# A change to a kernel

A Trainium2 kernel in raw Bass. Each change is traced through the code before it is run; then its result is given, and at the end why.

## The inputs

From the reference program:

~~~python
kernel_name = 'mk_xattn_ffn_d1_seqx_r8_d8a6bd'
~~~

The reference program's inputs, by name, type and shape:

~~~text
x: float32 [4, 512, 128]
ctx_1024: float32 [4, 154, 128]
mask_SxS2_ik0: int32 [512, 154]
L0_xattn_Wq: float32 [128, 128]
L0_xattn_bq: float32 [128]
L0_xattn_Wk: float32 [128, 128]
L0_xattn_bk: float32 [128]
L0_xattn_Wv: float32 [128, 128]
L0_xattn_bv: float32 [128]
L0_xattn_Wo: float32 [128, 128]
L0_xattn_bo: float32 [128]
L0_ffn_Wg: float32 [128, 16]
L0_ffn_W1: float32 [16, 128, 256]
L0_ffn_b1: float32 [16, 256]
L0_ffn_W11: float32 [16, 128, 256]
L0_ffn_b11: float32 [16, 256]
L0_ffn_W2: float32 [16, 256, 128]
L0_ffn_b2: float32 [16, 128]
L0_ffn_Ws1: float32 [128, 512]
L0_ffn_bs1: float32 [512]
L0_ffn_Ws11: float32 [128, 512]
L0_ffn_bs11: float32 [512]
L0_ffn_Ws2: float32 [512, 128]
L0_ffn_bs2: float32 [128]
~~~

## The kernel

This version passes the check below. Parts that the changes do not touch are left out, as marked.

~~~python
from contextlib import ExitStack
import concourse.bass as bass
from concourse import mybir
ALU = mybir.AluOpType
ACT = mybir.ActivationFunctionType
AX = mybir.AxisListType
F32 = mybir.dt.float32
F32R = mybir.dt.float32r
BF16 = mybir.dt.bfloat16
I32 = mybir.dt.int32
U32 = mybir.dt.uint32
P = 128
B, S, D = 4, 512, 128
NH, DK = 16, 8
SK = 154
SKP = 160
NG, HG = 4, 4
NE, H = 16, 256
NX = 18
NT = B * S // P
QT = S // P
TOK = B * S
EPS = 1e-5
MASKED = -float(2 ** 100)
BIG = 1e30
TILES = 2 * TOK // P + NE
SLOTS = TILES * P
XW = D + 2
TB = 8
NB = 3 * NE
C_ID = 0
C_MQ = 128
C_MK = 129
C_SELM = 130
C_SELO = 134
C_EPS = 138
C_DESC = 139
C_UP = 155
C_T128 = 283
C_LT = 299
C_TILE = 555
C_SPARE = C_TILE + TILES
C_DEST = C_SPARE + TILES
C_QUAD = C_DEST + 2 * NT
C_PART = C_QUAD + HG
C_EXP = C_PART + 3
C_END = C_EXP + NE
V_BQ, V_BK, V_B1, V_B11, V_BS2 = 0, 4, 8, 44, 80
V_END = 81
NPRE = 14
CW = SKP + P
BW = 2 * H + D
WE = 2 * H + 2 * D
RP = 10
LAG = 4
class Chain:
    def __init__(self, eng, sem):
        self.eng, self.sem, self.base, self.i, self.per, self.k = eng, sem, 0, 0, 0, 0
# ... lines 59 to 67 left out
def reach(eng, sem, i, per, k):
    if isinstance(i, int) and i * per + k <= 0:
        return
    eng.wait_ge(sem, i * per + k)
def first_of(i):
    return isinstance(i, int) and i == 0
def apart(eng, passed):
    eng.sem_inc(passed, 1)
def build(nc, x, ctx_t, wq, wk, wv, wo, mask_q, mask_k, mask_kl, bias_cols, bv_rows, bo_rows, wg, b_rows,
          w_ffn, consts, out):
    stack = ExitStack()
    with stack:
        def sb(name, shape, dt=F32):
            return stack.enter_context(nc.sbuf_tensor(name, shape, dt))
        def sem(name):
            return stack.enter_context(nc.semaphore(name))
        slot_dram = nc.dram_tensor("slot_rows", (SLOTS, XW), F32, kind="Internal").ap()
        result_dram = nc.dram_tensor("result_rows", (2 * TOK + SLOTS, D), F32, kind="Internal").ap()
        cst = sb("cst", [P, C_END])
        vec = sb("vec", [P, V_END])
        xs = sb("xs", [P, NT, D])
        x_hi, x_lo = sb("x_hi", [P, TOK], F32R), sb("x_lo", [P, TOK], F32R)
        bn, mv = sb("bn", [P, NT, 6]), sb("mv", [P, NT, 2])
        std, rstd, nmr = sb("std", [P, NT]), sb("rstd", [P, NT]), sb("nmr", [P, NT])
        zero = sb("zero", [P, XW])
        wg_s, wg_hi, wg_lo = sb("wg_s", [P, NE]), sb("wg_hi", [P, NE], F32R), sb("wg_lo", [P, NE], F32R)
        w_raw = sb("w_raw", [P, 2, WE])
        up_b, one_b = sb("up_b", [P, P], BF16), sb("one_b", [P, P], BF16)
        attention = ExitStack()
        def sa(name, shape, dt=F32):
            return attention.enter_context(nc.sbuf_tensor(name, shape, dt))
# ... lines 99 to 105 left out
        mbq, mbk = sa("mbq", [P, NG]), sa("mbk", [P, NG])
# ... lines 107 to 109 left out
        def ss(name, shape, dt=F32):
            return setup.enter_context(nc.sbuf_tensor(name, shape, dt))
# ... lines 112 to 116 left out
        xn = ss("xn", [P, NT, D])
        setup.close()
        c_hi, c_lo = sa("c_hi", [P, CW], F32R), sa("c_lo", [P, CW], F32R)
        k_part, k_stack = sa("k_part", [P, NG, SKP], F32R), sa("k_stack", [P, NG, SKP])
        ks, ksl = sa("ks", [P, NH, SKP], F32R), sa("ksl", [P, NG, HG, 32], F32R)
        v_all = sa("v_all", [P, 2, D])
        q_part, qs = sa("q_part", [P, 2, S], F32R), sa("qs", [P, NG, S], F32R)
        pf = sa("pf", [P, RP, S])
        o_s = sa("o_s", [P, S])
        rinv = sa("rinv", [P, QT, HG])
        on, on_t = sa("on", [P, QT, D]), sa("on_t", [P, S])
        attention.close()
        w = sb("w", [P, NX, 2, WE], F32R)
        xr = [sb(f"xr{k}", [P, NT, XW]) for k in range(2)]
        lg, top, one1, one2 = (sb(n, [P, NT, NE]) for n in ("lg", "top", "one1", "one2"))
        m1, m2, mi, g1, g2, ex = (sb(n, [P, NT]) for n in ("m1", "m2", "mi", "g1", "g2", "ex"))
        sel = sb("sel", [P, NT, NE], BF16)
        count, tiles, first_tile, end_tile = (sb(n, [P, NE]) for n in ("count", "tiles", "first_tile", "end_tile"))
# ... lines 135 to 142 left out
        def sh(name, shape, dt=F32):
            return shared.enter_context(nc.sbuf_tensor(name, shape, dt))
# ... lines 145 to 153 left out
        ps = stack.enter_context(nc.psum_tensor("ps", [P, 8, 512], F32))
        Q_, M_, KS_, ST_, O_, T_ = 0, 1, 2, 4, 6, 7
        CNT_, RANK_, AB_ = 2, 3, 4
        TX_, E_, TH_, Y_ = 0, 2, 4, 6
        (ld_x, ld_c, ld_w, ld_m, ld_ctx, ld_b, zeroed, dve_step, pool_passed, act_passed, dve_passed, pe_passed,
         cleared, consts_done, ln_var, ln_std, xn_done, xt_done, xhi_done, xlo_done, ctx_hi_done, ctx_split, k_mm,
         k_part_done, k_stack_done, ks_done, ksl_done, v_mm, v_done, rinv_done, vx_done, vl_done, q_mm,
         q_part_done, qs_done, smax_mm, max_done, mt_mm, qmax_done, st_mm, exp_done, pv_mm, os_done, ot_mm,
         on_done, ont_mm, ont_done, x1_mm, x1_done, w_split, b_step, lg_mm, ex_in, ex_done, copied, sel_done,
         rank_mm, slots_done, sent, tile_known, a_mm, b_mm, silu_done, h_done, hhi_done, hlo_done, w2_mm, yt_done,
         ytt_mm, x2_done, tx_mm, xghi_done, xglo_done, meta_done, e_mm, esilu_done, eh_done, th_mm, ehi_done,
         elo_done, ey_mm, yo_done, out_done, stored) = (sem(n) for n in (
            "ld_x ld_c ld_w ld_m ld_ctx ld_b zeroed dve_step pool_passed act_passed dve_passed pe_passed cleared "
            "consts_done ln_var ln_std xn_done xt_done xhi_done xlo_done ctx_hi_done ctx_split k_mm k_part_done "
            "k_stack_done ks_done ksl_done v_mm v_done rinv_done vx_done vl_done q_mm q_part_done qs_done smax_mm "
            "max_done mt_mm qmax_done st_mm exp_done pv_mm os_done ot_mm on_done ont_mm ont_done x1_mm x1_done "
            "w_split b_step lg_mm ex_in ex_done copied sel_done rank_mm slots_done sent tile_known a_mm b_mm "
            "silu_done h_done hhi_done hlo_done w2_mm yt_done ytt_mm x2_done tx_mm xghi_done xglo_done meta_done "
            "e_mm esilu_done eh_done th_mm ehi_done elo_done ey_mm yo_done out_done stored").split())
        ld_f = [sem(f"ld_f{par}") for par in range(2)]
# ... lines 174 to 176 left out
        ident = cst[:, C_ID:C_ID + P]
        block = stack.enter_context(nc.Block())
        @block.sync
        def _(sp):
            sp.dma_start(xs[:, :, :], x).then_inc(ld_x, 16)
            sp.dma_start(cst[:, :], consts).then_inc(ld_c, 16)
            sp.dma_start(vec[:, :], bias_cols).then_inc(ld_c, 16)
            for dst, src in ((wk_raw, wk), (wv_raw, wv), (wq_raw, wq), (bor, bo_rows), (wg_s, wg), (wo_s, wo),
                             (bvr, bv_rows)):
                sp.dma_start(dst[:, :], src).then_inc(ld_w, 16)
            sp.dma_start(mq_raw[:, :, :], mask_q).then_inc(ld_m, 16)
            sp.dma_start(mk_raw[:, :], mask_k).then_inc(ld_m, 16)
            sp.dma_start(mkl_raw[:, :], mask_kl).then_inc(ld_m, 16)
            sp.dma_start(ctx_s[:, :, :], ctx_t).then_inc(ld_ctx, 16)
            for e in range(2):
                sp.dma_start(w_raw[:, e, :], w_ffn[e, :, :]).then_inc(ld_f[e], 16)
            sp.wait_ge(cleared, 1)
            sp.dma_start(slot_dram.rearrange("(p s) n -> p s n", p=P),
                         zero[:, :].unsqueeze(1).to_broadcast([P, TILES, XW])).then_inc(zeroed, 16)
            with sp.Fori(1, NX // 2) as i:
                for par in range(2):
                    sp.wait_ge(w_split, i * 4 + (2 * par - 2))
                    sp.dma_start(w_raw[:, par, :],
                                 w_ffn[bass.ds(i * 2 + par, 1), :, :].rearrange("a p n -> (a p) n")).then_inc(ld_f[par], 16)
            sp.wait_ge(x1_done, B)
            sp.dma_start(b_raw[:, :], b_rows).then_inc(ld_b, 16)
            rows = slot_dram.rearrange("(g j p) n -> g p j n", p=P, j=4)
            sp.wait_ge(sent, 2 * NT * 16)
            sp.wait_ge(x2_done, B)
            for par in range(2):
                sp.dma_start(xg[:, par, :, :], rows[par]).then_inc(ld_g[par], 16)
            with sp.Fori(1, TILES // TB) as i:
                for par in range(2):
                    sp.wait_ge(tx_mm, i * 2 + (par - 1))
                    sp.wait_ge(meta_done, i * 2 + (par - 1))
                    sp.dma_start(xg[:, par, :, :], rows[bass.ds(i * 2 + par, 1), :, :, :].rearrange("g p j n -> (g p) j n")
                                 ).then_inc(ld_g[par], 16)
            for r in range(4):
                sp.wait_ge(returned[r], TILES // 4 * 16)
            for c in range(B):
                for k in range(2):
                    rows = result_dram[k * TOK + c * S:k * TOK + c * S + S, :].rearrange("(t p) d -> p t d", p=P)
                    sp.dma_start(xr[k][:, QT * c:QT * c + QT, 0:D], rows).then_inc(ld_r[c], 16)
            for c in range(B):
                sp.wait_ge(out_done, c + 1)
                sp.dma_start(out[:, QT * c:QT * c + QT, :], xs[:, QT * c:QT * c + QT, :]).then_inc(stored, 16)
            sp.wait_ge(zeroed, 16)
            sp.wait_ge(stored, 16 * B)
        @block.vector
        def _(dve):
            chain = Chain(dve, dve_step)
            link = chain.then
            def norm(src, dst, rnd):
                for t in range(NT):
                    last = dve.bn_stats(bn[:, t, :], src[:, t, :])
                link(last)
                for t in range(NT):
                    last = dve.bn_aggr(mv[:, t, :], bn[:, t, :])
                last.then_inc(ln_var, 1)
                dve.wait_ge(ln_std, rnd)
                link(dve.reciprocal(rstd[:, :], std[:, :]))
                link(dve.scalar_tensor_tensor(out=nmr[:, :], in0=mv[:, :, 0], scalar=-1.0, in1=rstd[:, :],
                                              op0=ALU.mult, op1=ALU.mult))
                for t in range(NT):
                    dve.tensor_scalar(dst[:, t, 0:D], src[:, t, :], rstd[:, t:t + 1], nmr[:, t:t + 1],
                                      ALU.mult, ALU.add).then_inc(xn_done, 1)
            def split_x(rnd):
                for c in range(4):
                    dve.wait_ge(xhi_done, 4 * (rnd - 1) + c + 1)
                    dve.tensor_tensor(x_lo[:, c * S:(c + 1) * S], ps[:, c, :],
                                      x_hi[:, c * S:(c + 1) * S].bitcast(F32), ALU.subtract).then_inc(xlo_done, 1)
            dve.memset(mpad[:, :, :, :], 0.0)
            dve.memset(vx[:, :, :], 0.0)
# ... lines 250 to 253 left out
            for j in range(HG):
                last = dve.memset(vl[32 * j:32 * j + 32, :, j, DK:DK + 1], 1.0)
            last.then_inc(cleared, 1)
            dve.wait_ge(ld_x, 16)
            norm(xs, xn, 1)
            dve.wait_ge(ld_c, 32)
            dve.wait_ge(ld_w, 112)
            dve.tensor_copy(up_b[:, :], cst[:, C_UP:C_UP + P])
# ... lines 262 to 279 left out
            for q in range(QT):
                rows = xs[:, :, :].rearrange("p (b q) d -> p b q d", q=QT)[:, :, q, :]
                last = dve.scalar_tensor_tensor(out=rows, in0=rows, scalar=row_nan[:, q:q + 1],
                                                in1=bor[:, :].unsqueeze(1).to_broadcast([P, B, D]),
                                                op0=ALU.add, op1=ALU.add)
            last.then_inc(consts_done, 1)
            split_x(1)
            def key_stack(b, m):
                reach(dve, k_part_done, b, 4, m + 1)
                reach(dve, ks_done, b, 16, 4 * m + 4 - 16)
                dve.scalar_tensor_tensor(out=k_stack[:, m % 4, :], in0=ps[:, Q_, 0:SKP],
                                         scalar=vec[:, V_BK + m % 4:V_BK + m % 4 + 1], in1=k_part[:, m % 4, :].bitcast(F32),
                                         op0=ALU.add, op1=ALU.subtract).then_inc(k_stack_done, 1)
            def q_stack(b, m):
                reach(dve, q_part_done, b, 4, m + 1)
                reach(dve, st_mm, b, 20, 5 * m + 5 - 20)
                dve.scalar_tensor_tensor(out=qs[:, m % 4, :], in0=ps[:, Q_, :],
                                         scalar=vec[:, V_BQ + m % 4:V_BQ + m % 4 + 1], in1=q_part[:, m % 2, :].bitcast(F32),
                                         op0=ALU.add, op1=ALU.subtract).then_inc(qs_done, 1)
            def row_max(b, m, q):
                for a in range(2):
                    reach(dve, smax_mm, b, 32, 8 * m + 2 * q + a + 1)
                    dve.tensor_reduce(mpad[:, m % 2, q, 96 + 2 * a:98 + 2 * a],
                                      ps[:, KS_ + a, 0:2 * SK].rearrange("p (c k) -> p c k", c=2),
                                      AX.X, ALU.max, negate=True).then_inc(max_done, 1)
            def normalize(b, m):
                reach(dve, ot_mm, b, 4, m + 1)
                if m % 4 == 0:
                    reach(dve, ont_mm, b, 1, m // 4)
                o = ps[:, T_, :].rearrange("p (q j c) -> p q j c", q=QT, j=HG)
                dve.reciprocal(rinv[:, :, :], o[:, :, :, DK]).then_inc(rinv_done, 1)
                reach(dve, rinv_done, b, 4, m + 1)
                dve.tensor_tensor(on[:, :, 32 * (m % 4):32 * (m % 4) + 32].rearrange("p q (j d) -> p q j d", d=DK),
                                  o[:, :, :, 0:DK], rinv[:, :, :].unsqueeze(3).to_broadcast([P, QT, HG, DK]),
                                  ALU.mult).then_inc(on_done, 1)
            def context_low(b, nb):
                reach(dve, ctx_hi_done, b, 1, nb + 1)
                dve.tensor_tensor(c_lo[:, :], ctx_s[:, bass.ds(b + nb, 1), :].rearrange("p a n -> p (a n)"),
                                  c_hi[:, :].bitcast(F32), ALU.subtract).then_inc(ctx_split, 1)
# ... lines 319 to 324 left out
            def add_attention(b, nb):
                reach(dve, x1_mm, b, 1, nb + 1)
                tiles = bass.ds((b + nb) * QT, QT)
                dve.tensor_tensor(xs[:, tiles, :], ps[:, T_, :].rearrange("p (q d) -> p q d", q=QT), xs[:, tiles, :],
                                  ALU.add).then_inc(x1_done, 1)
            def batch(b, last=False):
                for g in range(NG):
                    next1, next2 = not last or g + 1 < NG, not last or g + 2 < NG
                    if next1:
                        row_max(b, g + 1, 1)
                    if g == 3 and not last:
                        value_rows(b, 1)
                    if next2:
                        key_stack(b, g + 2)
                    if next1:
                        row_max(b, g + 1, 2)
                        row_max(b, g + 1, 3)
                    if g == 1 and not first_of(b):
                        add_attention(b, -1)
                    if g == 1 and not last:
                        context_low(b, 1)
                    if next2:
                        q_stack(b, g + 2)
                    if g or not first_of(b):
                        normalize(b, g - 1)
                    if next2:
                        row_max(b, g + 2, 0)
            context_low(0, 0)
            key_stack(0, 0)
            q_stack(0, 0)
            row_max(0, 0, 0)
# ... lines 356 to 365 left out
            batch(B - 1, last=True)
            normalize(B - 1, NG - 1)
            add_attention(B - 1, 0)
            dve.wait_ge(x1_done, B)
            norm(xs, xr[0], 2)
            split_x(2)
            dve.wait_ge(lg_mm, 1)
            link(dve.tensor_copy(lg[:, :, :], ps[:, CNT_, 0:NT * NE].rearrange("p (t e) -> p t e", e=NE)))
            def row(v):
                return v[:, :].unsqueeze(2).to_broadcast([P, NT, NE])
            desc = cst[:, C_DESC:C_DESC + NE].unsqueeze(1).to_broadcast([P, NT, NE])
            def first_max(of, m, one):
                link(dve.tensor_reduce(m[:, :], of[:, :, :], AX.X, ALU.max))
                link(dve.tensor_tensor(one[:, :, :], of[:, :, :], row(m), ALU.is_equal))
# ... lines 380 to 508 left out
        def _(pool):
            def key_stacks(b, m):
                reach(pool, k_stack_done, b, 4, m + 1)
                reach(pool, st_mm, b, 20, 5 * m + 5 - 20)
                apart(pool, pool_passed)
                for j in range(HG):
                    pool.tensor_scalar(ks[:, HG * (m % 4) + j, :], k_stack[:, m % 4, :],
                                       cst[:, C_SELM + j:C_SELM + j + 1],
                                       cst[:, C_SELO + j:C_SELO + j + 1], ALU.mult, ALU.add).then_inc(ks_done, 1)
                reach(pool, ks_done, b, 16, 4 * m + 4)
                apart(pool, pool_passed)
                pool.tensor_copy(ksl[:, m % 4, :, :],
                                 ks[:, HG * (m % 4):HG * (m % 4) + HG, P:SKP].bitcast(F32)).then_inc(ksl_done, 1)
            def values(b, m):
                reach(pool, v_done, b, 1, m // 4 + 1)
# ... lines 524 to 540 left out
            def batch(b, last=False):
                for g in range(NG):
                    if not last or g + 2 < NG:
                        key_stacks(b, g + 2)
                    if not last or g + 1 < NG:
                        values(b, g + 1)
                    if not last:
                        split_weights(b, g + 2)
# ... lines 549 to 581 left out
            def send(i):
                for k in range(TB):
                    reach(pool, yo_done, i, TB, k + 1)
                    apart(pool, pool_passed)
                    pool.indirect_dma_start(out=result_dram[:, :],
                                            out_offset=bass.IndirectOffsetOnAxis(ap=dest[:, k:k + 1], axis=0),
                                            in_=yo[:, k % 4, :], in_offset=None).then_inc(returned[k % 4], 16)
            send(0)
            with pool.Fori(1, TILES // TB) as i:
                send(i)
        @block.scalar
        def _(act):
            def std_dev(rnd):
                act.wait_ge(ln_var, rnd)
                act.activation(std[:, :], mv[:, :, 1], ACT.Sqrt, bias=cst[:, C_EPS:C_EPS + 1]).then_inc(ln_std, 1)
            def x_high(rnd):
                for c in range(4):
                    act.wait_ge(xt_done, 4 * (rnd - 1) + c + 1)
                    act.activation(x_hi[:, c * S:(c + 1) * S], ps[:, c, :], ACT.Copy).then_inc(xhi_done, 1)
            act.wait_ge(ld_c, 32)
            std_dev(1)
            x_high(1)
            act.wait_ge(consts_done, 1)
            act.wait_ge(ld_ctx, 16)
            def k_hi(b, m):
                reach(act, k_mm, b, 4, m + 1)
                reach(act, k_stack_done, b, 4, m + 1 - 4)
                act.activation(k_part[:, m % 4, :], ps[:, Q_, 0:SKP], ACT.Identity, bias=mbk[:, m % 4:m % 4 + 1],
                               scale=cst[:, C_MK:C_MK + 1]).then_inc(k_part_done, 1)
            def q_hi(b, m):
                reach(act, q_mm, b, 4, m + 1)
                reach(act, qs_done, b, 4, m - 1)
                act.activation(q_part[:, m % 2, :], ps[:, Q_, :], ACT.Identity, bias=mbq[:, m % 4:m % 4 + 1],
                               scale=cst[:, C_MQ:C_MQ + 1]).then_inc(q_part_done, 1)
            def q_max_rows(b, m):
                reach(act, mt_mm, b, 4, m + 1)
                act.activation(qs[96:128, m % 4, :], ps[96:128, M_, :], ACT.Copy).then_inc(qmax_done, 1)
            def exponent(b, g, t):
                n = 5 * g + t
                reach(act, st_mm, b, 20, n + 1)
                reach(act, pv_mm, b, 20, n + 1 - RP)
                act.activation(pf[:, n % RP, :], ps[:, ST_ + n % 2, :], ACT.Exp, scale=DK ** -0.5).then_inc(exp_done, 1)
            def context_high(b, nb):
                reach(act, k_mm, b, 4, 4 * nb)
                reach(act, v_mm, b, 1, nb)
                apart(act, act_passed)
                act.activation(c_hi[:, :], ctx_s[:, bass.ds(b + nb, 1), :].rearrange("p a n -> p (a n)"),
                               ACT.Copy).then_inc(ctx_hi_done, 1)
            def outputs(b, g):
                reach(act, pv_mm, b, 20, 5 * g + 5)
                reach(act, ot_mm, b, 4, g)
                act.activation(o_s[:, :], ps[:, O_, :], ACT.Copy).then_inc(os_done, 1)
            def turned_outputs(b, nb):
                reach(act, ont_mm, b, 1, nb + 1)
                reach(act, x1_mm, b, 1, nb)
                act.activation(on_t[:, :], ps[:, T_, :], ACT.Copy).then_inc(ont_done, 1)
            def batch(b, last=False):
                for g in range(NG):
                    next1, next2 = not last or g + 1 < NG, not last or g + 2 < NG
                    exponent(b, g, 0)
                    if next2:
                        k_hi(b, g + 2)
                    exponent(b, g, 1)
                    if g == 1 and not first_of(b):
                        turned_outputs(b, -1)
                    exponent(b, g, 2)
                    if g or not first_of(b):
                        outputs(b, g - 1)
                    if g == 1 and not last:
                        context_high(b, 1)
                    exponent(b, g, 3)
                    if next2:
                        q_hi(b, g + 2)
                    if next1:
                        q_max_rows(b, g + 1)
                    exponent(b, g, 4)
            context_high(0, 0)
            for m in range(2):
                k_hi(0, m)
                q_hi(0, m)
# ... lines 662 to 665 left out
            batch(B - 1, last=True)
            outputs(B - 1, NG - 1)
            turned_outputs(B - 1, 0)
            std_dev(2)
            x_high(2)
            act.activation(xr[1][:, :, 0:D], xr[0][:, :, 0:D], ACT.Copy).then_inc(copied, 1)
            act.wait_ge(ex_in, 1)
            act.activation(ex[:, :], m2[:, :], ACT.Exp).then_inc(ex_done, 1)
            def silu(k):
                u = k % 4
# ... lines 676 to 724 left out
        def _(pe):
            def split_mm(out_ap, w_hi_ap, w_lo_ap, m_hi_ap, m_lo_ap, start=True, stop=True):
                pe.matmul(out_ap, w_hi_ap, m_hi_ap, start=start, stop=False)
                pe.matmul(out_ap, w_hi_ap, m_lo_ap, start=False, stop=False)
                return pe.matmul(out_ap, w_lo_ap, m_hi_ap, start=False, stop=stop)
            def turn_tokens(of, rnd):
                for t in range(NT):
                    pe.wait_ge(xn_done, NT * (rnd - 1) + t + 1)
                    last = pe.transpose(ps[:, t // 4, (t % 4) * P:(t % 4 + 1) * P], of[:, t, 0:D], ident)
                    if t % 4 == 3:
                        last.then_inc(xt_done, 1)
            pe.wait_ge(ld_c, 32)
            turn_tokens(xn, 1)
            pe.wait_ge(xlo_done, 4)
            def keys(b, m):
                reach(pe, ctx_split, b, 1, m // 4 + 1)
                reach(pe, qs_done, b, 4, m)
                w = slice(P * (m % 4), P * (m % 4) + P)
                split_mm(ps[:, Q_, 0:SKP], wk_hi[:, w], wk_lo[:, w], c_hi[:, 0:SKP], c_lo[:, 0:SKP]).then_inc(k_mm, 1)
# ... lines 744 to 748 left out
            def values(b, nb):
                reach(pe, qmax_done, b, 4, 4 * nb)
                for a, w in enumerate((slice(0, P), slice(SKP, SKP + P))):
                    last = split_mm(ps[:, M_, D * a:D * a + D], c_hi[:, w], c_lo[:, w], wv_hi[:, :], wv_lo[:, :])
                last.then_inc(v_mm, 1)
            def score_rows(b, m, q):
                reach(pe, qs_done, b, 4, m + 1)
                reach(pe, ks_done, b, 16, 4 * m + 4)
                for a in range(2):
                    reach(pe, max_done, b, 32, 8 * m + 2 * q + a - 1)
                    o = ps[:, KS_ + a, 0:2 * SK].rearrange("p (c k) -> p c k", c=2)
                    h = HG * (m % 4) + 2 * a
                    pe.matmul(o, identb[:, :], mq_b[:, q:q + 1, :].to_broadcast([P, 2, SK]), start=True, stop=False)
                    pe.matmul(o, qs[0:96, m % 4, P * q:P * q + P], ks[0:96, h:h + 2, 0:SK],
                              start=False, stop=True).then_inc(smax_mm, 1)
            def turn_max(b, m):
                reach(pe, max_done, b, 32, 8 * m + 8)
                reach(pe, qmax_done, b, 4, m)
                reach(pe, v_done, b, 1, m // 4 + 1)
                for q in range(QT):
                    last = pe.transpose(ps[:, M_, P * q:P * q + P], mpad[:, m % 2, q, :], ident)
                last.then_inc(mt_mm, 1)
            def scores(b, m, t):
                n, g = 5 * m + t, m % 4
                if t == 0:
                    reach(pe, qmax_done, b, 4, m + 1)
                    reach(pe, ksl_done, b, 4, m + 1)
                reach(pe, exp_done, b, 20, n - 1)
                o = ps[:, ST_ + n % 2, :]
                if t == 0:
                    pe.matmul(o, repb[:, :, :], mkl_b[:, :], start=True, stop=False)
                    lhs = ksl[:, g, :, :]
                else:
                    pe.matmul(o, identb[:, :], mk_b[:, :], start=True, stop=False)
                    lhs = ks[:, HG * g + t - 1, 0:P]
                pe.matmul(o, lhs, qs[:, g, :], start=False, stop=True).then_inc(st_mm, 1)
            def weighted(b, m, t):
                n, g = 5 * m + t, m % 4
                if t == 0:
                    reach(pe, os_done, b, 4, m)
                    reach(pe, vx_done, b, 4, m + 1)
                    reach(pe, vl_done, b, 4, m + 1)
                    reach(pe, exp_done, b, 20, n + 5)
                    last = pe.matmul(ps[:, O_, :], vl[:, g, :, :], pf[:, n % RP, :], start=True, stop=False,
                                     skip_group_check=True)
                else:
                    j = t - 1
                    last = pe.matmul(ps[32 * j:32 * j + 32, O_, :], vx[:, HG * g + j, :], pf[:, n % RP, :],
                                     start=False, stop=True, skip_group_check=True)
                last.then_inc(pv_mm, 1)
            def turn_out(b, m):
                reach(pe, os_done, b, 4, m + 1)
                reach(pe, on_done, b, 4, m)
                if m % 4 == 0:
                    reach(pe, x1_done, b, 1, m // 4)
                for q in range(QT):
                    last = pe.transpose(ps[:, T_, P * q:P * q + P], o_s[:, P * q:P * q + P], ident)
                last.then_inc(ot_mm, 1)
            def turn_batch(b, nb):
                reach(pe, on_done, b, 4, 4 * nb + 4)
                for q in range(QT):
                    last = pe.transpose(ps[:, T_, P * q:P * q + P], on[:, q, :], ident)
                last.then_inc(ont_mm, 1)
            def project(b, nb):
                reach(pe, ont_done, b, 1, nb + 1)
                for q in range(QT):
                    last = pe.matmul(ps[:, T_, P * q:P * q + P], on_t[:, P * q:P * q + P], wo_s[:, :],
                                     start=True, stop=True)
                last.then_inc(x1_mm, 1)
            def batch(b, last=False):
                for g in range(NG):
                    next1, next2 = not last or g + 1 < NG, not last or g + 2 < NG
                    started = g or not first_of(b)
                    scores(b, g, 2)
                    if next2:
                        keys(b, g + 2)
                    if next1:
                        score_rows(b, g + 1, 1)
                    if g == 3 and not last:
                        values(b, 1)
                    if g == 1 and not first_of(b):
                        turn_batch(b, -1)
                    scores(b, g, 3)
                    if started:
                        for t in range(5):
                            weighted(b, g - 1, t)
                    if next1:
                        score_rows(b, g + 1, 2)
                    if g == 1 and not first_of(b):
                        project(b, -1)
                    scores(b, g, 4)
                    if next1:
                        score_rows(b, g + 1, 3)
                    if next2:
                        queries(b, g + 2)
                    if started:
                        turn_out(b, g - 1)
                    if next1:
                        turn_max(b, g + 1)
                        scores(b, g + 1, 0)
                        scores(b, g + 1, 1)
                    if next2:
                        score_rows(b, g + 2, 0)
            pe.wait_ge(consts_done, 1)
            keys(0, 0)
            queries(0, 0)
# ... lines 855 to 866 left out
            with pe.Fori(1, B - 1) as b:
                batch(b)
            batch(B - 1, last=True)
            for t in range(5):
                weighted(B - 1, NG - 1, t)
            turn_out(B - 1, NG - 1)
            turn_batch(B - 1, 0)
            project(B - 1, 0)
            turn_tokens(xr[0], 2)
            pe.wait_ge(xlo_done, 8)
            for t in range(NT):
                cols = slice(P * t, P * t + P)
                last = split_mm(ps[:, CNT_, NE * t:NE * t + NE], x_hi[:, cols], x_lo[:, cols], wg_hi[:, :], wg_lo[:, :])
            last.then_inc(lg_mm, 1)
            def first(k):
                reach(pe, silu_done, 0, 0, k - 1)
                reach(pe, h_done, 0, 0, k - 1)
                e, u, tok = k % 4 // 2, k % 2, slice(k // 4 * S, k // 4 * S + S)
                for m, done in ((0, a_mm), (1, b_mm)):
                    cols = slice(H * m + P * u, H * m + P * u + P)
                    split_mm(ps[:, AB_ + 2 * (k % 2) + m, :], w[:, e, 0, cols], w[:, e, 1, cols], x_hi[:, tok],
                             x_lo[:, tok]).then_inc(done, 1)
# ... lines 889 to 902 left out
            def rank_rows():
# ... lines 904 to 907 left out
                for t in range(NT - 1):
                    n = NT - 1 - t
                    last = pe.matmul(ps[:, RANK_, NE * (t + 1):NT * NE].rearrange("p (a e) -> p a e", e=NE), one_b[:, :],
                                     sel[:, t:t + 1, :].to_broadcast([P, n, NE]), start=False, stop=True,
                                     skip_group_check=True)
                last.then_inc(rank_mm, 1)
            first(0)
            first(1)
            rank_rows()
            for k in range(2, 16 + LAG + 2):
                if k < 16:
# ... lines 919 to 1003 left out
def kernel(x, ctx_1024, mask_SxS2_ik0, L0_xattn_Wq, L0_xattn_bq, L0_xattn_Wk, L0_xattn_bk, L0_xattn_Wv, L0_xattn_bv,
# ... lines 1005 to 1009 left out
    def stacked(w):
        return np.tile(np.asarray(w).T.reshape(D, NG, 1, 32), (1, 1, 4, 1)).reshape(D, NG * P)
    def stacked_bias(v):
        return np.tile(np.asarray(v).reshape(NG, 1, 32), (1, 4, 1)).reshape(NG, P).T
# ... lines 1014 to 1029 left out
    arrays = {
# ... lines 1031 to 1041 left out
        "bv_rows": np.tile(np.asarray(L0_xattn_bv), (P, 1)),
        "bo_rows": np.tile(np.asarray(L0_xattn_bo), (P, 1)),
        "wg": L0_ffn_Wg,
        "b_rows": np.tile(np.concatenate([L0_ffn_b1, L0_ffn_b11, L0_ffn_b2], axis=1), (3, 1)),
# ... lines 1046 to 1050 left out
    aps = [nc.dram_tensor(name, a.shape, mybir.dt.from_np(a.dtype), kind="ExternalInput").ap()
           for name, a in arrays.items()]
    out = nc.dram_tensor("out", (P, NT, D), F32, kind="ExternalOutput").ap()
# ... lines 1054 to 1057 left out
~~~

## The check

Each version is built for the chip and then run in the instruction-level simulator with its race detector on. The run must end, and the outputs must be finite and agree with the reference within bounds. A version can fail by a data race, a semaphore race, a deadlock, NaN or inf, wrong values, a read of memory that it has not written, or a refusal by the build. The simulator fills memory that was never written with NaN and refuses most reads of bytes that still belong to an earlier tile.

## Change 1, to the kernel above

~~~diff
--- before.py
+++ after.py
@@ -51,7 +51,7 @@
 CW = SKP + P
 BW = 2 * H + D
 WE = 2 * H + 2 * D
-RP = 10
+RP = 5
 LAG = 4
 class Chain:
     def __init__(self, eng, sem):
@@ -89,6 +89,10 @@
         x_hi, x_lo = sb("x_hi", [P, TOK], F32R), sb("x_lo", [P, TOK], F32R)
         bn, mv = sb("bn", [P, NT, 6]), sb("mv", [P, NT, 2])
         std, rstd, nmr = sb("std", [P, NT]), sb("rstd", [P, NT]), sb("nmr", [P, NT])
+        xr = [sb("xr0", [P, NT, XW])]
+        lg = sb("lg", [P, NT, NE])
+        on_t = sb("on_t", [P, S])
+        xn_b, lgt = on_t[:, :].rearrange("p (q d) -> p q d", q=QT), on_t[0:NE, :]
         zero = sb("zero", [P, XW])
         wg_s, wg_hi, wg_lo = sb("wg_s", [P, NE]), sb("wg_hi", [P, NE], F32R), sb("wg_lo", [P, NE], F32R)
         w_raw = sb("w_raw", [P, 2, WE])
@@ -117,18 +121,18 @@
         xn = ss("xn", [P, NT, D])
         setup.close()
         c_hi, c_lo = sa("c_hi", [P, CW], F32R), sa("c_lo", [P, CW], F32R)
-        k_part, k_stack = sa("k_part", [P, NG, SKP], F32R), sa("k_stack", [P, NG, SKP])
+        k_part, k_stack = sa("k_part", [P, 2, SKP], F32R), sa("k_stack", [P, 2, SKP])
         ks, ksl = sa("ks", [P, NH, SKP], F32R), sa("ksl", [P, NG, HG, 32], F32R)
         v_all = sa("v_all", [P, 2, D])
         q_part, qs = sa("q_part", [P, 2, S], F32R), sa("qs", [P, NG, S], F32R)
         pf = sa("pf", [P, RP, S])
         o_s = sa("o_s", [P, S])
         rinv = sa("rinv", [P, QT, HG])
-        on, on_t = sa("on", [P, QT, D]), sa("on_t", [P, S])
+        on = sa("on", [P, QT, D])
         attention.close()
         w = sb("w", [P, NX, 2, WE], F32R)
-        xr = [sb(f"xr{k}", [P, NT, XW]) for k in range(2)]
-        lg, top, one1, one2 = (sb(n, [P, NT, NE]) for n in ("lg", "top", "one1", "one2"))
+        xr.append(sb("xr1", [P, NT, XW]))
+        top, one1, one2 = (sb(n, [P, NT, NE]) for n in ("top", "one1", "one2"))
         m1, m2, mi, g1, g2, ex = (sb(n, [P, NT]) for n in ("m1", "m2", "mi", "g1", "g2", "ex"))
         sel = sb("sel", [P, NT, NE], BF16)
         count, tiles, first_tile, end_tile = (sb(n, [P, NE]) for n in ("count", "tiles", "first_tile", "end_tile"))
@@ -156,18 +160,20 @@
         CNT_, RANK_, AB_ = 2, 3, 4
         TX_, E_, TH_, Y_ = 0, 2, 4, 6
         (ld_x, ld_c, ld_w, ld_m, ld_ctx, ld_b, zeroed, dve_step, pool_passed, act_passed, dve_passed, pe_passed,
-         cleared, consts_done, ln_var, ln_std, xn_done, xt_done, xhi_done, xlo_done, ctx_hi_done, ctx_split, k_mm,
+         cleared, consts_done, ln_var, ln_std, ln_step, normed, turned_mm, turned_hi, turned_lo, lgt_mm, lgt_done,
+         lgt_turned, xn_done, xt_done, xhi_done, xlo_done, ctx_hi_done, ctx_split, k_mm,
          k_part_done, k_stack_done, ks_done, ksl_done, v_mm, v_done, rinv_done, vx_done, vl_done, q_mm,
          q_part_done, qs_done, smax_mm, max_done, mt_mm, qmax_done, st_mm, exp_done, pv_mm, os_done, ot_mm,
-         on_done, ont_mm, ont_done, x1_mm, x1_done, w_split, b_step, lg_mm, ex_in, ex_done, copied, sel_done,
+         on_done, ont_mm, ont_done, x1_mm, x1_done, w_split, b_step, lg_done, ex_in, ex_done, copied, sel_done,
          rank_mm, slots_done, sent, tile_known, a_mm, b_mm, silu_done, h_done, hhi_done, hlo_done, w2_mm, yt_done,
          ytt_mm, x2_done, tx_mm, xghi_done, xglo_done, meta_done, e_mm, esilu_done, eh_done, th_mm, ehi_done,
          elo_done, ey_mm, yo_done, out_done, stored) = (sem(n) for n in (
             "ld_x ld_c ld_w ld_m ld_ctx ld_b zeroed dve_step pool_passed act_passed dve_passed pe_passed cleared "
-            "consts_done ln_var ln_std xn_done xt_done xhi_done xlo_done ctx_hi_done ctx_split k_mm k_part_done "
+            "consts_done ln_var ln_std ln_step normed turned_mm turned_hi turned_lo lgt_mm lgt_done "
+            "lgt_turned xn_done xt_done xhi_done xlo_done ctx_hi_done ctx_split k_mm k_part_done "
             "k_stack_done ks_done ksl_done v_mm v_done rinv_done vx_done vl_done q_mm q_part_done qs_done smax_mm "
             "max_done mt_mm qmax_done st_mm exp_done pv_mm os_done ot_mm on_done ont_mm ont_done x1_mm x1_done "
-            "w_split b_step lg_mm ex_in ex_done copied sel_done rank_mm slots_done sent tile_known a_mm b_mm "
+            "w_split b_step lg_done ex_in ex_done copied sel_done rank_mm slots_done sent tile_known a_mm b_mm "
             "silu_done h_done hhi_done hlo_done w2_mm yt_done ytt_mm x2_done tx_mm xghi_done xglo_done meta_done "
             "e_mm esilu_done eh_done th_mm ehi_done elo_done ey_mm yo_done out_done stored").split())
         ld_f = [sem(f"ld_f{par}") for par in range(2)]
@@ -226,23 +232,56 @@
         def _(dve):
             chain = Chain(dve, dve_step)
             link = chain.then
-            def norm(src, dst, rnd):
-                for t in range(NT):
-                    last = dve.bn_stats(bn[:, t, :], src[:, t, :])
-                link(last)
+            def statistics(tiles, rows):
+                for t, row in zip(tiles, rows):
+                    last = dve.bn_stats(bn[:, t, :], row)
+                return last
+            def first_norm():
+                link(statistics(range(NT), (xs[:, t, :] for t in range(NT))))
                 for t in range(NT):
                     last = dve.bn_aggr(mv[:, t, :], bn[:, t, :])
                 last.then_inc(ln_var, 1)
-                dve.wait_ge(ln_std, rnd)
+                dve.wait_ge(ln_std, 1)
                 link(dve.reciprocal(rstd[:, :], std[:, :]))
                 link(dve.scalar_tensor_tensor(out=nmr[:, :], in0=mv[:, :, 0], scalar=-1.0, in1=rstd[:, :],
                                               op0=ALU.mult, op1=ALU.mult))
                 for t in range(NT):
-                    dve.tensor_scalar(dst[:, t, 0:D], src[:, t, :], rstd[:, t:t + 1], nmr[:, t:t + 1],
+                    dve.tensor_scalar(xn[:, t, :], xs[:, t, :], rstd[:, t:t + 1], nmr[:, t:t + 1],
                                       ALU.mult, ALU.add).then_inc(xn_done, 1)
-            def split_x(rnd):
+            def batch_rows(b, nb, q):
+                return xs[:, bass.ds((b + nb) * QT + q, 1), :].rearrange("p a d -> p (a d)")
+            def batch_statistics(b, nb):
+                reach(dve, x1_done, b, 1, nb + 1)
+                apart(dve, dve_passed)
+                statistics(range(QT), (batch_rows(b, nb, q) for q in range(QT))).then_inc(ln_step, 1)
+                reach(dve, ln_step, b, 3, 3 * nb + 1)
+                apart(dve, dve_passed)
+                for q in range(QT):
+                    last = dve.bn_aggr(mv[:, q, :], bn[:, q, :])
+                last.then_inc(ln_var, 1)
+            def batch_norm(b, nb):
+                reach(dve, ln_std, b, 1, nb + 2)
+                dve.reciprocal(rstd[:, 0:QT], std[:, 0:QT]).then_inc(ln_step, 1)
+                reach(dve, ln_step, b, 3, 3 * nb + 2)
+                dve.scalar_tensor_tensor(out=nmr[:, 0:QT], in0=mv[:, 0:QT, 0], scalar=-1.0, in1=rstd[:, 0:QT],
+                                         op0=ALU.mult, op1=ALU.mult).then_inc(ln_step, 1)
+                reach(dve, ln_step, b, 3, 3 * nb + 3)
+                reach(dve, turned_lo, b, 1, nb)
+                for q in range(QT):
+                    last = dve.tensor_scalar(xn_b[:, q, :], batch_rows(b, nb, q), rstd[:, q:q + 1], nmr[:, q:q + 1],
+                                             ALU.mult, ALU.add)
+                last.then_inc(normed, 1)
+            def batch_low(b, nb):
+                reach(dve, turned_hi, b, 1, nb + 1)
+                tok = bass.ds((b + nb) * S, S)
+                dve.tensor_tensor(x_lo[:, tok], ps[:, T_, :], x_hi[:, tok].bitcast(F32), ALU.subtract).then_inc(turned_lo, 1)
+            def batch_logits(b, nb):
+                reach(dve, lgt_turned, b, 1, nb + 1)
+                dve.tensor_copy(lg[:, bass.ds((b + nb) * QT, QT), :],
+                                ps[:, T_, 0:QT * NE].rearrange("p (t e) -> p t e", e=NE)).then_inc(lg_done, 1)
+            def split_x():
                 for c in range(4):
-                    dve.wait_ge(xhi_done, 4 * (rnd - 1) + c + 1)
+                    dve.wait_ge(xhi_done, c + 1)
                     dve.tensor_tensor(x_lo[:, c * S:(c + 1) * S], ps[:, c, :],
                                       x_hi[:, c * S:(c + 1) * S].bitcast(F32), ALU.subtract).then_inc(xlo_done, 1)
             dve.memset(mpad[:, :, :, :], 0.0)
@@ -255,7 +294,7 @@
                 last = dve.memset(vl[32 * j:32 * j + 32, :, j, DK:DK + 1], 1.0)
             last.then_inc(cleared, 1)
             dve.wait_ge(ld_x, 16)
-            norm(xs, xn, 1)
+            first_norm()
             dve.wait_ge(ld_c, 32)
             dve.wait_ge(ld_w, 112)
             dve.tensor_copy(up_b[:, :], cst[:, C_UP:C_UP + P])
@@ -283,12 +322,12 @@
                                                 in1=bor[:, :].unsqueeze(1).to_broadcast([P, B, D]),
                                                 op0=ALU.add, op1=ALU.add)
             last.then_inc(consts_done, 1)
-            split_x(1)
+            split_x()
             def key_stack(b, m):
                 reach(dve, k_part_done, b, 4, m + 1)
-                reach(dve, ks_done, b, 16, 4 * m + 4 - 16)
-                dve.scalar_tensor_tensor(out=k_stack[:, m % 4, :], in0=ps[:, Q_, 0:SKP],
-                                         scalar=vec[:, V_BK + m % 4:V_BK + m % 4 + 1], in1=k_part[:, m % 4, :].bitcast(F32),
+                reach(dve, ks_done, b, 16, 4 * m - 4)
+                dve.scalar_tensor_tensor(out=k_stack[:, m % 2, :], in0=ps[:, Q_, 0:SKP],
+                                         scalar=vec[:, V_BK + m % 4:V_BK + m % 4 + 1], in1=k_part[:, m % 2, :].bitcast(F32),
                                          op0=ALU.add, op1=ALU.subtract).then_inc(k_stack_done, 1)
             def q_stack(b, m):
                 reach(dve, q_part_done, b, 4, m + 1)
@@ -338,9 +377,14 @@
                         key_stack(b, g + 2)
                     if next1:
                         row_max(b, g + 1, 2)
+                    if g == 3 and not first_of(b):
+                        batch_logits(b, -1)
+                    if next1:
                         row_max(b, g + 1, 3)
                     if g == 1 and not first_of(b):
                         add_attention(b, -1)
+                    if g == 2 and not first_of(b):
+                        batch_low(b, -1)
                     if g == 1 and not last:
                         context_low(b, 1)
                     if next2:
@@ -349,6 +393,9 @@
                         normalize(b, g - 1)
                     if next2:
                         row_max(b, g + 2, 0)
+                    if g == 1 and not first_of(b):
+                        batch_statistics(b, -1)
+                        batch_norm(b, -1)
             context_low(0, 0)
             key_stack(0, 0)
             q_stack(0, 0)
@@ -366,11 +413,11 @@
             batch(B - 1, last=True)
             normalize(B - 1, NG - 1)
             add_attention(B - 1, 0)
-            dve.wait_ge(x1_done, B)
-            norm(xs, xr[0], 2)
-            split_x(2)
-            dve.wait_ge(lg_mm, 1)
-            link(dve.tensor_copy(lg[:, :, :], ps[:, CNT_, 0:NT * NE].rearrange("p (t e) -> p t e", e=NE)))
+            batch_statistics(B - 1, 0)
+            batch_norm(B - 1, 0)
+            batch_low(B - 1, 0)
+            batch_logits(B - 1, 0)
+            dve.wait_ge(lg_done, B)
             def row(v):
                 return v[:, :].unsqueeze(2).to_broadcast([P, NT, NE])
             desc = cst[:, C_DESC:C_DESC + NE].unsqueeze(1).to_broadcast([P, NT, NE])
@@ -512,7 +559,7 @@
                 reach(pool, st_mm, b, 20, 5 * m + 5 - 20)
                 apart(pool, pool_passed)
                 for j in range(HG):
-                    pool.tensor_scalar(ks[:, HG * (m % 4) + j, :], k_stack[:, m % 4, :],
+                    pool.tensor_scalar(ks[:, HG * (m % 4) + j, :], k_stack[:, m % 2, :],
                                        cst[:, C_SELM + j:C_SELM + j + 1],
                                        cst[:, C_SELO + j:C_SELO + j + 1], ALU.mult, ALU.add).then_inc(ks_done, 1)
                 reach(pool, ks_done, b, 16, 4 * m + 4)
@@ -591,22 +638,33 @@
                 send(i)
         @block.scalar
         def _(act):
-            def std_dev(rnd):
-                act.wait_ge(ln_var, rnd)
-                act.activation(std[:, :], mv[:, :, 1], ACT.Sqrt, bias=cst[:, C_EPS:C_EPS + 1]).then_inc(ln_std, 1)
-            def x_high(rnd):
+            def std_dev(n):
+                act.activation(std[:, 0:n], mv[:, 0:n, 1], ACT.Sqrt, bias=cst[:, C_EPS:C_EPS + 1]).then_inc(ln_std, 1)
+            def batch_std(b, nb):
+                reach(act, ln_var, b, 1, nb + 2)
+                std_dev(QT)
+            def batch_high(b, nb):
+                reach(act, turned_mm, b, 1, nb + 1)
+                apart(act, act_passed)
+                act.activation(x_hi[:, bass.ds((b + nb) * S, S)], ps[:, T_, :], ACT.Copy)
+                act.activation(xr[0][:, bass.ds((b + nb) * QT, QT), 0:D], xn_b[:, :, :], ACT.Copy).then_inc(turned_hi, 1)
+            def batch_logits(b, nb):
+                reach(act, lgt_mm, b, 1, nb + 1)
+                act.activation(lgt[:, :], ps[0:NE, T_, :], ACT.Copy).then_inc(lgt_done, 1)
+            def x_high():
                 for c in range(4):
-                    act.wait_ge(xt_done, 4 * (rnd - 1) + c + 1)
+                    act.wait_ge(xt_done, c + 1)
                     act.activation(x_hi[:, c * S:(c + 1) * S], ps[:, c, :], ACT.Copy).then_inc(xhi_done, 1)
             act.wait_ge(ld_c, 32)
-            std_dev(1)
-            x_high(1)
+            act.wait_ge(ln_var, 1)
+            std_dev(NT)
+            x_high()
             act.wait_ge(consts_done, 1)
             act.wait_ge(ld_ctx, 16)
             def k_hi(b, m):
                 reach(act, k_mm, b, 4, m + 1)
-                reach(act, k_stack_done, b, 4, m + 1 - 4)
-                act.activation(k_part[:, m % 4, :], ps[:, Q_, 0:SKP], ACT.Identity, bias=mbk[:, m % 4:m % 4 + 1],
+                reach(act, k_stack_done, b, 4, m - 1)
+                act.activation(k_part[:, m % 2, :], ps[:, Q_, 0:SKP], ACT.Identity, bias=mbk[:, m % 4:m % 4 + 1],
                                scale=cst[:, C_MK:C_MK + 1]).then_inc(k_part_done, 1)
             def q_hi(b, m):
                 reach(act, q_mm, b, 4, m + 1)
@@ -641,20 +699,26 @@
                     exponent(b, g, 0)
                     if next2:
                         k_hi(b, g + 2)
+                    if g or not first_of(b):
+                        outputs(b, g - 1)
                     exponent(b, g, 1)
                     if g == 1 and not first_of(b):
                         turned_outputs(b, -1)
                     exponent(b, g, 2)
-                    if g or not first_of(b):
-                        outputs(b, g - 1)
                     if g == 1 and not last:
                         context_high(b, 1)
                     exponent(b, g, 3)
+                    if g == 2 and not first_of(b):
+                        batch_high(b, -1)
+                    if g == 3 and not first_of(b):
+                        batch_logits(b, -1)
                     if next2:
                         q_hi(b, g + 2)
                     if next1:
                         q_max_rows(b, g + 1)
                     exponent(b, g, 4)
+                    if g == 1 and not first_of(b):
+                        batch_std(b, -1)
             context_high(0, 0)
             for m in range(2):
                 k_hi(0, m)
@@ -666,8 +730,9 @@
             batch(B - 1, last=True)
             outputs(B - 1, NG - 1)
             turned_outputs(B - 1, 0)
-            std_dev(2)
-            x_high(2)
+            batch_std(B - 1, 0)
+            batch_high(B - 1, 0)
+            batch_logits(B - 1, 0)
             act.activation(xr[1][:, :, 0:D], xr[0][:, :, 0:D], ACT.Copy).then_inc(copied, 1)
             act.wait_ge(ex_in, 1)
             act.activation(ex[:, :], m2[:, :], ACT.Exp).then_inc(ex_done, 1)
@@ -727,14 +792,14 @@
                 pe.matmul(out_ap, w_hi_ap, m_hi_ap, start=start, stop=False)
                 pe.matmul(out_ap, w_hi_ap, m_lo_ap, start=False, stop=False)
                 return pe.matmul(out_ap, w_lo_ap, m_hi_ap, start=False, stop=stop)
-            def turn_tokens(of, rnd):
+            def turn_tokens():
                 for t in range(NT):
-                    pe.wait_ge(xn_done, NT * (rnd - 1) + t + 1)
-                    last = pe.transpose(ps[:, t // 4, (t % 4) * P:(t % 4 + 1) * P], of[:, t, 0:D], ident)
+                    pe.wait_ge(xn_done, t + 1)
+                    last = pe.transpose(ps[:, t // 4, (t % 4) * P:(t % 4 + 1) * P], xn[:, t, :], ident)
                     if t % 4 == 3:
                         last.then_inc(xt_done, 1)
             pe.wait_ge(ld_c, 32)
-            turn_tokens(xn, 1)
+            turn_tokens()
             pe.wait_ge(xlo_done, 4)
             def keys(b, m):
                 reach(pe, ctx_split, b, 1, m // 4 + 1)
@@ -801,9 +866,32 @@
                 reach(pe, on_done, b, 4, m)
                 if m % 4 == 0:
                     reach(pe, x1_done, b, 1, m // 4)
+                if m % 4 == 1:
+                    reach(pe, turned_lo, b, 1, m // 4)
+                if m % 4 == 2:
+                    reach(pe, lg_done, b, 1, m // 4)
                 for q in range(QT):
                     last = pe.transpose(ps[:, T_, P * q:P * q + P], o_s[:, P * q:P * q + P], ident)
                 last.then_inc(ot_mm, 1)
+            def turn_normed(b, nb):
+                reach(pe, normed, b, 1, nb + 1)
+                if nb:
+                    reach(pe, on_done, b, 4, 1)
+                for q in range(QT):
+                    last = pe.transpose(ps[:, T_, P * q:P * q + P], xn_b[:, q, :], ident)
+                last.then_inc(turned_mm, 1)
+            def logits(b, nb):
+                reach(pe, turned_lo, b, 1, nb + 1)
+                if nb:
+                    reach(pe, on_done, b, 4, 2)
+                tok = bass.ds((b + nb) * S, S)
+                split_mm(ps[0:NE, T_, :], wg_hi[:, :], wg_lo[:, :], x_hi[:, tok], x_lo[:, tok]).then_inc(lgt_mm, 1)
+            def turn_logits(b, nb):
+                reach(pe, lgt_done, b, 1, nb + 1)
+                apart(pe, pe_passed)
+                for q in range(QT):
+                    last = pe.transpose(ps[:, T_, NE * q:NE * q + NE], lgt[:, P * q:P * q + P], ident[0:NE, 0:NE])
+                last.then_inc(lgt_turned, 1)
             def turn_batch(b, nb):
                 reach(pe, on_done, b, 4, 4 * nb + 4)
                 for q in range(QT):
@@ -828,14 +916,17 @@
                         values(b, 1)
                     if g == 1 and not first_of(b):
                         turn_batch(b, -1)
+                    if g == 3 and not first_of(b):
+                        logits(b, -1)
                     scores(b, g, 3)
-                    if started:
-                        for t in range(5):
-                            weighted(b, g - 1, t)
                     if next1:
                         score_rows(b, g + 1, 2)
                     if g == 1 and not first_of(b):
                         project(b, -1)
+                    if g == 2 and not first_of(b):
+                        turn_normed(b, -1)
+                    if g == 3 and not first_of(b):
+                        turn_logits(b, -1)
                     scores(b, g, 4)
                     if next1:
                         score_rows(b, g + 1, 3)
@@ -847,6 +938,8 @@
                         turn_max(b, g + 1)
                         scores(b, g + 1, 0)
                         scores(b, g + 1, 1)
+                    for t in range(5):
+                        weighted(b, g, t)
                     if next2:
                         score_rows(b, g + 2, 0)
             pe.wait_ge(consts_done, 1)
@@ -867,17 +960,12 @@
             with pe.Fori(1, B - 1) as b:
                 batch(b)
             batch(B - 1, last=True)
-            for t in range(5):
-                weighted(B - 1, NG - 1, t)
             turn_out(B - 1, NG - 1)
             turn_batch(B - 1, 0)
             project(B - 1, 0)
-            turn_tokens(xr[0], 2)
-            pe.wait_ge(xlo_done, 8)
-            for t in range(NT):
-                cols = slice(P * t, P * t + P)
-                last = split_mm(ps[:, CNT_, NE * t:NE * t + NE], x_hi[:, cols], x_lo[:, cols], wg_hi[:, :], wg_lo[:, :])
-            last.then_inc(lg_mm, 1)
+            turn_normed(B - 1, 0)
+            logits(B - 1, 0)
+            turn_logits(B - 1, 0)
             def first(k):
                 reach(pe, silu_done, 0, 0, k - 1)
                 reach(pe, h_done, 0, 0, k - 1)
@@ -912,6 +1000,7 @@
                                      skip_group_check=True)
                 last.then_inc(rank_mm, 1)
             first(0)
+            pe.wait_ge(lg_done, B)
             first(1)
             rank_rows()
             for k in range(2, 16 + LAG + 2):
~~~

### Trace

1. The diff, hunk by hunk.
   - `RP` goes from 10 to 5, so `pf` has five slots.
   - `xr[0]`, `lg` and `on_t` are allocated before the attention stack. `xn_b` and `lgt` are views of `on_t`.
   - `k_part` and `k_stack` shrink to two slots.
   - Eight semaphores are new, and `lg_done` replaces `lg_mm`.
   - DVE: the second layer norm, the `x_lo` split and the logits copy become per-batch helpers placed in groups g=1, 2 and 3 of the next batch. `key_stack` uses `m % 2`.
   - Pool: `k_stack` is read at `m % 2`.
   - ACT: `batch_std`, `batch_high` and `batch_logits` are added, and `outputs` moves before `exponent(b, g, 1)`.
   - PE: `turn_normed`, `logits` and `turn_logits` use bank 7 (`T_`). `weighted(b, g)` moves from group g+1 to the end of group g. `wait_ge(lg_done, B)` precedes `first(1)`.

2. Space. Early persistent bytes grow by 8320 + 1024 + 2048 = 11392. The attention stack loses 10240 (`pf`), 2560 (key buffers) and 2048 (`on_t`), 14848 in all, so its end moves down 3456 bytes. The tail after `w` loses 9344, so the final layout grows by 2048. The setup peak grows by up to 11392. Many allocations are left out, so neither total can be formed. `w` overlaps the same bytes of the attention region as before, relative to its own start.

3. Names. The tuple and the string both list `ln_step normed turned_mm turned_hi turned_lo lgt_mm lgt_done lgt_turned` in the same place, and `lg_done` stands where `lg_mm` stood. The count stays below the 256 on the core, of which some are reserved.

4. Two key slots. Is slot 0 reused early at m=2? `k_hi` waits `k_stack_done >= m - 1` = 1, so stack 0 has read `k_part` slot 0. `key_stack` waits `ks_done >= 4*m - 4` = 4, so all four Pool reads of `k_stack` slot 0 are done. A batch has four m, so parity survives the batch edge: b=1, m=0 waits 12 + 0 = 12, which covers m=0..2 of batch 0. Closed.

5. Five `pf` slots. Exponent n waits `pv_mm >= n - 4`, so weighted n-5 is done. Could this deadlock? `weighted(g, 0)` waits `exp_done >= 5g+5`, the whole of group g. Ahead of it on PE stand `scores(g+1, 0)`, which needs 5g+4, and `scores(g+1, 1)`, which needs 5g+5. None needs an exponent of group g+1. `exponent(g+1, 0)` then needs `pv_mm >= 5g+1`, issued already in group g. For g=3 of the last batch the scores are absent and `weighted` still runs, which is why the tail calls went. Twenty n per batch divide by five.

6. Bank 6 and `o_s`. `weighted(g)` waits `os_done >= 4b+g`, the copy by `outputs(g-1)`, now ahead of `exponent(g, 1)`. That copy waits `pv_mm >= 5g` (PE group g-1) and `ot_mm >= g-1`, which is `turn_out(g-2)`, also in PE group g-1. `vx_done >= g+1` comes from Pool group g-1; the body of `values` is left out in part. No cycle appears.

7. Bank 7, b=1, in PE order: `turn_out(-1)`; group 1 `turn_batch`, `project`, `turn_out(0)`; group 2 `turn_normed`, `turn_out(1)`; group 3 `logits`, `turn_logits`, `turn_out(2)`.
   - `turn_out(0)` waits `x1_done >= 1`, after the DVE read of the projection.
   - `turn_normed` waits `normed >= 1` and `on_done >= 5`, so `normalize(0)` has read the bank.
   - `turn_out(1)` waits `turned_lo >= 1`. `batch_low` waited `turned_hi`, raised by the second ACT instruction, after the bank read on a queue that the Trainium skill calls strict FIFO.
   - `logits` waits `turned_lo >= 1` and `on_done >= 6`. `turn_logits` waits `lgt_done`. `turn_out(2)` waits `lg_done >= 1`.
   - The tail omits `on_done` when nb=0, but `normed >= 4` follows `x1_done >= 4`, which follows the read by `add_attention`.
   So bank 7 has one user at a time, as the skill's rule against two engines in one bank and quadrant requires.

8. Deadlock in the groups, b=1.
   - Group 1: DVE ends with `batch_norm`, waiting `ln_std >= 2` from `batch_std` after `exponent(1, 4)`. That needs `scores(1, 4)` and `turn_max(2)`, hence `row_max(2, 3)`, earlier on DVE. `row_max(3, 0)`, ahead of the statistics, needs `weighted(1)` and so `exponent(1, 4)`, which waits on nothing later on DVE.
   - Group 2: `turn_normed` needs only group-1 DVE work. `batch_high` follows `exponent(2, 3)`, whose scores precede `turn_normed`. `batch_low` follows `row_max(3, 3)`, whose matmuls need `exp_done >= 5b-group` count 13 at `scores(2, 4)`, that is exponents before `batch_high`.
   - Group 3: `turn_logits` needs ACT `batch_logits` after `exponent(3, 3)`, and `scores(3, 3)` is already issued. DVE `batch_logits` sits before `row_max(4, 3)`, while `score_rows(4, 3)` needs `max_done` only through `row_max(4, 2)`. Free of cycles.
   (The group 2 figure is plainly 13 within the batch, plus 20b.)

9. `on_t` has three uses. `turned_outputs` writes it and `project` reads it. `batch_norm` writes `xn_b` after `x1_done`, so `project` is finished. ACT and PE read `xn_b` before `turned_hi`; `lgt` is written after `lgt_mm`, which follows `turned_lo`. The next `turned_outputs` waits `ont_mm`, after `turn_logits` on PE, and `turn_out(2)` had waited `lg_done` besides. No overlap remains.

10. Small statistics. `ln_step` waits are 3(b-1)+1, +2, +3: 1, 2, 3 at b=1, and 10, 11, 12 in the tail (b=3, nb=0), matching three increments a round. `ln_var` and `ln_std` reach 2 after one initial round, as `nb + 2` asks. Every dependent same-engine read (`bn`, `rstd`, `nmr`) has a wait.

11. `x_hi` reuse. Does a query still read batch b-1's tokens? Its last queries would be m=2, 3, issued two groups ahead, so by group 1 of batch b-1; the helper's body is left out. `turned_mm` is raised later on PE, and matmuls complete in order.

12. Operands. `lgt` slices are [16,128] with `ident[0:NE, 0:NE]`, output [128,16]. The logits output is 16 partitions by 512 fp32, one bank. `wg_hi` and `wg_lo` are now read in batch 1; their writer is left out.

13. Tail. After `x1_done >= 4`, SP and others may reuse attention space. The remaining work touches `bn`, `mv`, `on_t`, `x_hi`, `xr[0]`, `lg` and `wg`, all outside that stack. The ACT copy to `xr[1]` reads ACT's own writes, ordered through `turned_hi`, `turned_lo`, `lgt_mm`. `first(0)` takes banks 4 and 5, whose exponents `weighted` awaited; `first(1)` takes 6 and 7 behind `lg_done >= 4`.

14. Weighing. No printed line gives a race, cycle or wrong slot. The riskiest access is the shared use of `on_t` and bank 7, closed by the `turned_lo`, `lg_done` and `ont_mm` waits. What remains open is space and the unseen writer of `wg_hi`. A pass is forecast.

Verdict before the run: it passes the check (chance of passing: 79 in 100).

### Result

The version passed the check.

## Why change 1 passed

A near version failed with a data race:

~~~text
PsumBankConflict: PSUM bank conflict (core 0): DVE READ(ps) and the earlier PE WRITE(ps) both use PSUM bank 7, partitions 0-31, and nothing orders them: the earlier instruction is PE instruction #848 and engine DVE is only synchronized with PE instructions through #836.
Prior Instruction I-3990 :  PE Matmult out=[dt.float32@ps_set+3584:[[4096, 128], [1, 512]]] in=[dt.float32r@x_hi_set:[[2048, 128], [1, 512]], dt.float32r@w_set+1152:[[27648, 128], [1, 128]]] start_tensor_calc=False stop_tensor_calc=True tile_size=(128, 128) tile_position=(0, 0)  update:S[b_mm]++1
[cut]
~~~

From that version to this one:

~~~diff
--- before.py
+++ after.py
@@ -1001,4 +1001,5 @@
                 last.then_inc(rank_mm, 1)
             first(0)
+            pe.wait_ge(lg_done, B)
             first(1)
             rank_rows()
~~~

One place that breaks without an added wait is PSUM bank 7 after the last batch. The change moves the logits from `ps[:, CNT_, ...]` (bank 2) to `T_`, bank 7, so the last DVE read there before `first` is `batch_logits(B - 1, 0)`, which copies into `lg`. PE then runs `first(0)` on banks 4 and 5 and `first(1)` on `AB_ + 2 * (k % 2) + m`, banks 6 and 7. For k = 1 both `reach` calls have target 0 and return without a wait. Only `pe.wait_ge(lg_done, B)` makes PE wait for that copy.

The near version differs by exactly that line. Its message names a DVE read of bank 7 and a PE write that updates `b_mm`. The operand `w_set+1152` fits k = 1: 768 + 384, the low half of the second weight matrix. DVE was synchronized through #836; #848 is 12 later, as many as the matmuls of `first(0)` and `first(1)`, six each. So #836 is likely the last transpose of `turn_logits`, and the read likely the `lg` copy.

The deciding rule is the message's, and the Trainium skill agrees: two engines must not use one PSUM bank and quadrant unordered. Before the change, the last bank-7 read preceded the second `xn_done` round, for which PE waited. The simulator pass settles nothing about the chip.

The trace in hindsight. The forecast was right. Step 13 decided it: "`first(1)` takes 6 and 7 behind `lg_done >= 4`". Step 14 named bank 7 and `lg_done` but not that added wait by its line.

Step 8 wrote "`exp_done >= 5b-group count 13`"; the target is 20b + 13, as its closing parenthesis corrects. Its conclusion stands.

Step 7 leaned on "strict FIFO" for the order of two ACT instructions, though that wording does not state completion order. Steps 6, 11 and 12 rested partly on left-out lines: `values`, `queries` and the writer of `wg_hi`. In the simulator the pass settles those; the pass, which includes the build, also settles the open space totals of step 2.

To carry over. When a change moves an intermediate result to another PSUM bank, find the next phase's first write to that bank and check that its engine waits for the last reader; a helper whose first-trip waits have target 0 supplies none.
